# A change to a kernel

A Trainium2 kernel in raw Bass. Each change is traced through the code before it is run; then its result is given, and at the end why.

## The inputs

From the reference program:

~~~python
kernel_name = 'mk_seq_postln_d2_jaxref_r8_93d863'
~~~

The reference program's inputs, by name, type and shape:

~~~text
L0_attn_x: float32 [16, 512, 128]
L0_attn_Wq: float32 [128, 128]
L0_attn_Wk: float32 [128, 128]
L0_attn_Wv: float32 [256, 128]
L0_attn_Wg: float32 [256, 128]
L0_attn_Wo: float32 [128, 256]
L0_attn_g_norm_w: float32 [64]
L0_ffn_router_kernel_DE: float32 [128, 8]
L0_ffn_kernel_gating_EDF: float32 [8, 128, 256]
L0_ffn_kernel_up_EDF: float32 [8, 128, 256]
L0_ffn_kernel_down_EFD: float32 [8, 256, 128]
L1_attn_Wq: float32 [8, 16, 16]
L1_attn_Wk: float32 [8, 16, 16]
L1_attn_Wv: float32 [8, 16, 16]
L1_attn_W1: float32 [128, 128]
L1_attn_W2: float32 [128, 128]
L1_attn_gn_w: float32 [128]
L1_attn_gn_b: float32 [128]
L1_ffn_Wg: float32 [128, 8]
L1_ffn_W1: float32 [8, 128, 512]
L1_ffn_W3: float32 [8, 128, 512]
L1_ffn_W2: float32 [8, 512, 128]
~~~

## The kernel

This version passes the check below. Parts that the changes do not touch are left out, as marked.

~~~python
import concourse.bass as bass
from concourse import mybir
from contextlib import ExitStack
P = 128
SEQS, T, D = 16, 512, 128
CH = T // P
TILES = SEQS * CH
TOKENS = SEQS * T
E, TOPK = 8, 2
ROWS = 256
STEPS = TOKENS * TOPK // ROWS + E - 1
EARLY = 11
SURE = (EARLY * T * TOPK - E * (ROWS - 1) + ROWS - 1) // ROWS
EARLY_STEPS = EARLY * T * TOPK // ROWS + E - 1
REGION = TOKENS + ROWS
WIDE = D + 2
# ... lines 17 to 26 left out
U32 = mybir.dt.uint32
# ... lines 28 to 31 left out
    def __init__(self, n, half, odd, quarter=None, slot=None):
        self.n, self.half, self.odd, self.quarter, self.slot = n, half, odd, quarter, slot
# ... lines 34 to 41 left out
def wait_count(eng, sem, n):
    if isinstance(n, int) and n <= 0:
        return
    eng.wait_ge(sem, n)
class Chain:
# ... lines 47 to 49 left out
        self.eng, self.t, self.k = eng, t, 0
    def link(self, ins):
        self.k += 1
        ins.then_inc(self.sem, 1)
        self.eng.wait_ge(self.sem, self.t.n * self.per + self.k)
# ... lines 55 to 57 left out
def run_steps(eng, first, last, count, lags, body, between=(), unroll=2):
# ... lines 59 to 69 left out
def build(nc, x, x_T, w_proj, wo, gnorm, rope, router0, gate0, up0, down0,
# ... lines 71 to 78 left out
    with whole:
# ... lines 80 to 89 left out
        xres = keep("xres", [P, TILES, D])
        top_l = keep("top_l", [P, SEQS, TOPK * CH])
        logits = keep("logits", [P, TILES, E])
        w_top = keep("w_top", [P, SEQS, TOPK * CH])
        base = keep("base", [P, E])
        c_steps = keep("c_steps", [1, STEPS])
        c_place = keep("c_place", [P, TOPK, TILES])
# ... lines 97 to 112 left out
        sent_sems = [[whole.enter_context(nc.semaphore(f"sent{l}{i}")) for i in range(2)] for l in range(2)]
# ... lines 114 to 132 left out
        def wait_apart(eng, at=4):
            if eng is nc.gpsimd:
                return nc.gpsimd.tensor_tensor(mark[:, at:at + 1], c_half[0:1, 0:1], c_half[0:1, 0:1], ALU.add)
            return nc.vector.memset(mark[:, at:at + 1], 0.0)
        class InverseRoot:
            ROUNDS = 3
            LINKS = 2 + 3 * ROUNDS
            def __init__(self, name, sb, sem, n):
                self.half = sb(name + "_half", [P, n])
# ... lines 142 to 145 left out
            def compute(self, dve, v, t):
                L = self.chain.link
                self.chain.start(dve, t)
                nc.vector.tensor_scalar(self.half[:], v[:], -0.5, None, ALU.mult)
# ... lines 150 to 152 left out
                for _ in range(self.ROUNDS):
                    L(nc.vector.tensor_tensor(self.sq[:], self.y[:], self.y[:], ALU.mult))
                    L(nc.vector.tensor_tensor(self.sq[:], self.sq[:], self.half[:], ALU.mult))
# ... lines 156 to 158 left out
        class Norm:
# ... lines 160 to 188 left out
            def apply(self, act, r, to, t, done):
                act.wait_ge(self.inv, t.n + 1)
                for c in range(CH):
                    last = nc.scalar.activation(to[:, c, :], r[:, c, :], ACT.Identity, bias=self.bias[t.odd][:, c:c + 1],
                                                scale=self.rstd[t.odd][:, c:c + 1])
                last.then_inc(done, 1)
        class CenteredNorm:
# ... lines 196 to 221 left out
            def apply(self, act, r, to, t, done):
                act.wait_ge(self.inv, t.n + 1)
                for c in range(CH):
                    last = nc.scalar.activation(to[:, c, :], r[:, c, :], ACT.Copy, scale=self.rstd[t.odd][:, c:c + 1])
                last.then_inc(done, 1)
        class Router:
            def __init__(self, name, sb, sem, w_router, keep_logits):
                self.w, self.keep_logits = w_router, keep_logits
                self.dif = [sb(f"{name}_dif{i}", [P, CH]) for i in range(2)]
                self.th = [sb(f"{name}_th{i}", [P, CH]) for i in range(2)]
# ... lines 232 to 237 left out
                self.mi = sb(name + "_mi", [P, CH, 8], U32)
                self.ix = sb(name + "_ix", [P, TOPK, CH])
                self.pick = sb(name + "_pick", [P, TOPK * CH, E])
                self.picked = sb(name + "_picked", [P, CH, E], BF16)
                self.rows = sb(name + "_rows", [P, CH, E])
                self.rowk = sb(name + "_rowk", [P, TOPK * CH, E])
                self.dst = sb(name + "_dst", [P, TOPK * CH])
                self.idx = [sb(f"{name}_idx{i}", [P, TOPK * CH], U32) for i in range(2)]
# ... lines 246 to 251 left out
                self.ranks_mm = sem(name + "_ranks_mm")
                self.idx_there = sem(name + "_idx_there")
                self.x = [[sb(f"{name}_x{k}{i}", [P, CH, WIDE]) for i in range(2)] for k in range(TOPK)]
# ... lines 255 to 260 stand in the diff
                last.then_inc(self.tp, 1)
            def logits_mm(self, pe, bank, t):
                pe.wait_ge(self.xT_there, t.n + 1)
                wait_count(pe, self.idx_there, t.n)
# ... lines 265 to 268 left out
            def choose(self, dve, lg, t):
# ... lines 270 to 272 left out
                if self.keep_logits:
                    nc.vector.tensor_copy(logits[:, bass.ds(t.n * CH, CH), :], lg)
# ... lines 275 to 283 left out
                if self.keep_logits:
                    nc.vector.tensor_copy(top_l[:, bass.ds(t.n, 1), :].rearrange("p o (k c) -> p (o k) c", k=TOPK),
                                          self.mx[:, :, 0:TOPK].rearrange("p c k -> p k c"))
# ... lines 287 to 290 left out
                ch.link(nc.vector.tensor_copy(self.ix[:], self.mi[:, :, 0:TOPK].rearrange("p c k -> p k c")))
                ch.link(nc.vector.tensor_tensor(
                    self.pick[:], c_iota[:].unsqueeze(1).to_broadcast([P, TOPK * CH, E]),
                    self.ix[:].rearrange("p k c -> p (k c)").unsqueeze(2).to_broadcast([P, TOPK * CH, E]),
# ... lines 295 to 312 left out
            def rows_of(self, dve, bank, t):
# ... lines 314 to 319 left out
                nc.vector.tensor_tensor(base[:], bank[:, CH * E:CH * E + E], base[:], ALU.add)
                for k in range(TOPK):
                    last = nc.vector.tensor_tensor(self.rowk[:, k * CH:(k + 1) * CH, :],
                                                   self.pick[:, k * CH:(k + 1) * CH, :], self.rows[:], ALU.mult)
                ch.link(last)
                ch.link(nc.vector.tensor_reduce(self.dst[:], self.rowk[:], AX.X, ALU.add))
                ch.end()
                nc.vector.tensor_copy(self.idx[t.odd][:], self.dst[:]).then_inc(self.idx_there, 1)
            def clear_weights(self, pool):
                for k in range(TOPK):
                    for i in range(2):
                        nc.gpsimd.memset(self.x[k][i][:, :, D + 1:WIDE], 0.0).then_inc(self.cleared, 1)
                pool.wait_ge(self.cleared, 2 * TOPK)
            def tanh_of(self, act, t):
                act.wait_ge(self.dif_there, t.n + 1)
# ... lines 335 to 355 stand in the diff
                    pool.wait_ge(self.copied, t.n + 1)
                    pool.wait_ge(self.places, TOPK * t.n + TOPK)
                if pace:
                    pool.wait_ge(pace, count)
                if q == 0 or pace:
                    wait_apart(pool, 5 + 2 * q + t.odd)
                for j in (2 * q, 2 * q + 1):
# ... lines 363 to 369 stand in the diff
                self.cnt_i, self.til_i = sb("t_cnt_i", [P, E], I32), sb("t_til_i", [P, E], I32)
                self.free_i = sb("t_free_i", [1, E], I32)
                self.past, self.past_n = sb("t_past", [1, STEPS, E]), sb("t_past_n", [1, STEPS, E])
                self.ex, self.exc, self.before, self.rowf = (
                    sb("t_" + n, [1, STEPS]) for n in ("ex", "exc", "before", "rowf"))
                self.free, self.filled = sem("t_free"), sem("t_filled")
                self.chain = Chain(sem("t_chain"))
            def fill(self, sp):
                sp.dma_start(scattered[E * REGION:, :], spare[E * ROWS:, :]).then_inc(self.filled, 16)
                sp.wait_ge(self.free, 1)
                for e in range(E):
                    row = sp.value_load(self.free_i[0:1, e:e + 1], min_val=0, max_val=E * REGION - ROWS)
                    sp.dma_start(scattered[bass.ds(row, ROWS), :], spare[e * ROWS:(e + 1) * ROWS, :]
# ... lines 383 to 422 left out
        SCATTERS = 16 * TOPK * CH
        def retention0():
            ph = ExitStack()
            with ph:
                def sb(name, shape, dt=F32):
                    return ph.enter_context(nc.sbuf_tensor("a_" + name, shape, dt))
# ... lines 429 to 461 left out
                norm = Norm("n", sb, sem)
# ... lines 463 to 466 left out
                T0, T1, U, O = psum[0:4]
# ... lines 468 to 494 left out
                consts = [(c_causal, causal), (c_iota, iota_e), (c_region, region0), (c_steps, iota_s), (c_place, place)]
                @block.sync
                def _(sp):
                    def load(t):
                        wait_count(sp, x_there, t.n - 1)
                        sp.dma_start(xT[t.odd][:], x_T[bass.ds(t.n, 1)].rearrange("b d t -> d (b t)")
                                     ).then_inc(s_x[t.odd], 16)
                    def body(ts):
# ... lines 503 to 505 left out
                        if isinstance(ts[0].n, int) and ts[0].n == 0:
# ... lines 507 to 513 left out
                        if isinstance(ts[0].n, int) and 1 <= ts[0].n <= 4:
                            q = ts[0].n - 1
                            sp.dma_start(xres[:, q * 16:(q + 1) * 16, :],
                                         x_seq[:, q * 4:(q + 1) * 4].rearrange("p b c d -> p (b c) d")
                                         ).then_inc(s_xr, 16)
                        if isinstance(ts[0].n, int) and 2 <= ts[0].n < 2 + E:
# ... lines 520 to 523 left out
                def _(pool):
# ... lines 525 to 531 left out
                    def body(ts):
                        z, _, b, c, d, e, f = ts
                        if f and not (isinstance(f.n, int) and f.n >= SEQS - 5):
# ... lines 535 to 557 left out
                    for i in range(2):
                        pool.wait_ge(router.sent[i], SCATTERS * SEQS // 2)
                @block.scalar
                def _(act):
                    def turned_logits(d):
                        act.wait_ge(lgT_mm, d.n + 1)
                        wait_count(act, router.lg_mm, d.n)
                        nc.scalar.copy(lgT[:], T1[:, 0:P]).then_inc(lgT_there, 1)
                    def body(ts):
# ... lines 567 to 571 left out
                        if z:
                            act.wait_ge(s_x[z.odd], z.half * 16 + 16)
                            wait_count(act, g_mm, z.n - 1)
                            nc.scalar.copy(x_hi[z.odd][:], xT[z.odd][:]).then_inc(x_hi_there, 1)
                        if c and not b:
                            act.wait_ge(ogT_mm, c.n + 1)
                            nc.scalar.copy(ogT[:], TT).then_inc(ogT_ev, 1)
                        if d:
                            wait_count(act, router.sent[d.odd], SCATTERS * d.half)
                            wait_count(act, x1_kept, d.n - 1)
                            norm.apply(act, r, x1[d.odd][:, :, 0:D], d, x1_there)
                        if a:
                            act.wait_ge(v_mm, a.n + 1)
                            nc.scalar.copy(v[a.odd][:], B01.rearrange("p b (c n) -> p (b c) n", c=2)).then_inc(v_ev, 1)
# ... lines 586 to 590 left out
                        if d:
                            act.wait_ge(router.tp, d.n + 1)
                            nc.scalar.copy(router.xT[:], T0).then_inc(router.xT_there, 1)
# ... lines 594 to 596 left out
                            nc.scalar.copy(xres[:, bass.ds(d.n * CH, CH), :], x1[d.odd][:, :, 0:D]).then_inc(x1_kept, 1)
# ... lines 598 to 605 left out
                        if c and b:
                            act.wait_ge(ogT_mm, c.n + 1)
                            nc.scalar.copy(ogT[:], TT).then_inc(ogT_ev, 1)
# ... lines 609 to 614 left out
                    nc.scalar.copy(w_hi[:], w_raw[:]).then_inc(w_hi_there, 1)
                    run_steps(act, last, last, SEQS, lags, body)
                @block.vector
                def _(dve):
# ... lines 619 to 651 left out
                    def body(ts):
# ... lines 653 to 659 left out
                        if d:
# ... lines 661 to 664 left out
                            nc.vector.tensor_tensor(r[:], T0.rearrange("p (c d) -> p c d", c=CH),
                                                    xres[:, bass.ds(d.n * CH, CH), :], ALU.add).then_inc(r_there, 1)
# ... lines 667 to 710 left out
                def _(pe):
# ... lines 712 to 767 left out
                    def body(ts):
# ... lines 769 to 804 left out
                        if b:
                            pe.wait_ge(kt_ev, b.n + 1)
                            if e:
                                pe.wait_ge(router.idx_there, e.n + 1)
# ... lines 809 to 838 left out
                        if d:
                            pe.wait_ge(lgT_there, d.n + 1)
                            wait_count(pe, router.idx_there, d.n)
# ... lines 842 to 849 left out
        def experts(layer):
# ... lines 851 to 854 left out
            with ph:
                def sb(name, shape, dt=F32):
                    return ph.enter_context(nc.sbuf_tensor(f"e{layer}_" + name, shape, dt))
# ... lines 858 to 860 left out
                idx = [sb(f"idx{i}", [P, ROWS // P], U32) for i in range(4)]
# ... lines 862 to 883 left out
                at_there, idx_there, wt_there = sem("at_there"), sem("idx_there"), sem("wt_there")
                wt = sb("wt", [P, STEPS, ROWS // P])
                s_lx, s_ex, s_dif, s_th = sem("lx"), sem("ex_there"), sem("dif"), sem("th")
# ... lines 887 to 909 left out
                def _(pool):
                    def body(ts):
                        d = ts[0]
                        if d:
                            pool.wait_ge(idx_there, d.n + 1)
# ... lines 915 to 917 left out
                            for i in range(ROWS // P):
                                nc.gpsimd.indirect_dma_start(
                                    out=expert_out, out_offset=bass.IndirectOffsetOnAxis(
                                        ap=idx[d.slot][:, i:i + 1], axis=0),
                                    in_=ysb[d.slot][:, i, :], in_offset=None).then_inc(st[d.slot], 16)
# ... lines 923 to 926 left out
                def _(act):
                    def body(ts):
                        _, b, c = ts[:3]
                        if b:
# ... lines 931 to 935 left out
                            nc.scalar.copy(x_hi[b.slot][:], TP[b.odd][:, 0:ROWS]).then_inc(x_hi_there, 1)
# ... lines 937 to 944 left out
                        if d:
# ... lines 946 to 948 left out
                            nc.scalar.copy(idx[d.slot][:], at[:, bass.ds(d.n, 1), :].rearrange("p o r -> p (o r)")).then_inc(idx_there, 1)
                            if layer:
                                act.wait_ge(wt_there, d.n + 1)
                                for i in range(ROWS // P):
                                    last_i = nc.scalar.activation(
                                        ysb[d.slot][:, i, :], YB[d.odd][:, i * D:(i + 1) * D], ACT.Copy,
                                        scale=wt[:, bass.ds(d.n, 1), i:i + 1].rearrange("p o i -> p (o i)"))
                                last_i.then_inc(y_there, 1)
                            else:
                                nc.scalar.copy(ysb[d.slot][:], YB[d.odd][:, 0:ROWS].rearrange("p (r d) -> p r d", d=D)
# ... lines 959 to 972 left out
                def _(dve):
# ... lines 974 to 995 left out
                    def body(ts):
                        _, b, c, _ = ts
                        if b:
                            e = dve.value_load(t_ex[0:1, bass.ds(b.n, 1)], min_val=0, max_val=E - 1)
                            dve.wait_ge(ld[b.slot], b.quarter * 16 + 16)
                            nc.vector.tensor_copy(at[:, bass.ds(b.n, 1), :].rearrange("p o r -> p (o r)"), xg[b.slot][:, :, D:D + 1].rearrange("p r o -> p (r o)")
                                                  ).then_inc(at_there, 1)
                            if layer:
                                nc.vector.tensor_copy(wt[:, bass.ds(b.n, 1), :].rearrange("p o r -> p (o r)"),
                                                      xg[b.slot][:, :, D + 1:WIDE].rearrange("p r o -> p (r o)")
                                                      ).then_inc(wt_there, 1)
                            dve.wait_ge(w_hi_there, b.n + 1)
                            nc.vector.tensor_tensor(
                                w_lo[b.slot][:], w_gu[:, bass.ds(e, 1), :, 0:F].rearrange("p o g f -> p (o g) f"),
# ... lines 1010 to 1022 left out
                def _(pe):
                    pe.wait_ge((s_wx0, s_wx1)[layer], 16 * 3 * E)
                    def body(ts):
# ... lines 1026 to 1045 left out
                        if d:
                            e = pe.value_load(t_ex[0:1, bass.ds(d.n, 1)], min_val=0, max_val=E - 1)
                            pe.wait_ge(h_there, PAIRS * d.n + PAIRS)
                            wait_count(pe, y_there, d.n - 1)
                            for i in range(ROWS // P):
                                for f in range(FC):
                                    mm = nc.tensor.matmul(YB[d.odd][:, i * D:(i + 1) * D],
                                                          h[d.slot][:, f, i * P:(i + 1) * P],
                                                          w_dn[:, bass.ds(e, 1), f, :].rearrange("p o d -> p (o d)"),
# ... lines 1055 to 1057 left out
        class Combine:
            def __init__(self, sb, sem, slots):
                self.slots = slots
                self.wt = [sb(f"cw{i}", [P, TOPK * CH]) for i in range(slots)]
                self.y = [sb(f"cy{i}", [P, TOPK * CH, D]) for i in range(slots)]
                self.r = [sb(f"cr{i}", [P, CH, D]) for i in range(slots)]
                self.norm = CenteredNorm("cn", sb, sem)
# ... lines 1065 to 1070 left out
            def round(self, t):
                return t.quarter if self.slots == 4 else t.half
            def weights(self, dve, t):
                wait_count(dve, self.used, t.n + 1 - self.slots)
                nc.vector.tensor_copy(self.wt[self.slot(t)][:],
                                      w_top[:, bass.ds(t.n, 1), :].rearrange("p o n -> p (o n)")
                                      ).then_inc(self.wt_there, 1)
            def load(self, sp, t):
                wait_count(sp, self.used, t.n + 1 - self.slots)
                for k in range(TOPK):
                    sp.dma_start(self.y[self.slot(t)][:, k * CH:(k + 1) * CH, :],
                                 results[:, bass.ds(t.n + k * SEQS, 1)].rearrange("p o c d -> p (o c) d")
                                 ).then_inc(self.got[self.slot(t)], 16)
            def wait_loaded(self, eng, t):
                eng.wait_ge(self.got[self.slot(t)], 16 * TOPK * self.round(t) + 16 * TOPK)
                eng.wait_ge(self.wt_there, t.n + 1)
            def sum(self, dve, t):
# ... lines 1088 to 1090 left out
                for c in range(CH):
                    last = nc.vector.scalar_tensor_tensor(
                        r[:, c, :], y[:, c, :], w[:, c:c + 1],
                        xres[:, bass.ds(t.n * CH + c, 1), :].rearrange("p o d -> p (o d)"), ALU.mult, ALU.add)
# ... lines 1095 to 1097 left out
            def add_second(self, dve, t):
                self.sum_second(dve, t)
                self.norm.statistics(dve, self.r[self.slot(t)], t)
# ... lines 1101 to 1107 left out
        class SplitTables:
            def __init__(self, sb, over, sem):
                def row(name, n, dt=F32):
                    return sb("t_" + name, [1, n], dt)
                self.one = sb("t_one", [P, 2 * E])
                self.cnt, self.ful, self.cum, self.top_, self.bot = (sb("t_" + n, [P, E]) for n in ("cnt", "ful", "cum", "top", "bot"))
                self.cnt_i, self.ful_i = sb("t_cnt_i", [P, E], I32), sb("t_ful_i", [P, E], I32)
                self.done = sb("t_done", [P, E])
# ... lines 1116 to 1122 stand in the diff
                self.chain = Chain(sem("t_chain"))
            def spare_tiles(self, sp):
                sp.dma_start(scattered[E * REGION:, :], spare[E * ROWS:, :]).then_inc(self.filled, 16)
            def fill(self, sp):
                sp.wait_ge(self.free, 1)
                for e in range(E):
                    row = sp.value_load(self.free_i[0:1, e:e + 1], min_val=0, max_val=E * REGION - ROWS)
                    sp.dma_start(scattered[bass.ds(row, ROWS), :], spare[e * ROWS:(e + 1) * ROWS, :]
# ... lines 1131 to 1138 left out
            def first(self, dve):
                L = self.chain.link
                self.chain.start(dve, Turn(0, 0, 0))
                k = slice(0, SURE)
# ... lines 1143 to 1149 left out
                nc.vector.tensor_tensor(past, c_steps[:, k].unsqueeze(2).to_broadcast([1, SURE, E]),
                                        cum[0:1, :].unsqueeze(1).to_broadcast([1, SURE, E]), ALU.is_ge)
                L(nc.vector.tensor_scalar(self.done[:], self.done[:], float(SURE), 0.0, ALU.add, ALU.max))
                nc.vector.tensor_tensor(self.done[:], self.done[:], ful[:], ALU.min)
                nc.vector.tensor_reduce(ex, past, AX.X, ALU.add)
                L(nc.vector.tensor_tensor(past_n, past, ful[0:1, :].unsqueeze(1).to_broadcast([1, SURE, E]), ALU.mult))
# ... lines 1156 to 1175 left out
            def second_steps(self):
                n = STEPS - SURE
                past, past_n = (a[:].rearrange("o (s e) -> o s e", e=2 * E) for a in (self.past2, self.past2_n))
                return n, slice(SURE, STEPS), past, past_n
# ... lines 1180 to 1196 left out
        def second_layer():
            ph = ExitStack()
            with ph:
                places = dict(early_places)
                def sb(name, shape, dt=F32):
                    places[name] = (nc.sbuf_base + 31) // 32 * 32
                    return ph.enter_context(nc.sbuf_tensor("b_" + name, shape, dt))
                def over(name, shape, where, dt=F32, skip=0):
                    return nc.alloc_sbuf_tensor_at(name, shape, dt, offset=places[where] + skip)
# ... lines 1206 to 1220 left out
                S = sb("S", [P, CH - 1, P])
# ... lines 1222 to 1226 left out
                sgT = [sb(f"sgT{i}", [P, T]) for i in range(2)]
                oT = sb("oT", [P, T])
                r = sb("r", [P, CH, D])
# ... lines 1230 to 1236 stand in the diff
                B = psum[4:8]
                LG, RK = U[:, 384:384 + CH * E], U[:, 416:416 + CH * E + E]
                VB = O[:, 0:CH * H1]
# ... lines 1240 to 1242 left out
                idx = [sb(f"e_idx{i}", [P, ROWS // P], U32) for i in range(4)]
                xg = [sb(f"e_xg{i}", [P, ROWS // P, WIDE]) for i in range(4)]
                x_hi = [sb(f"e_x_hi{i}", [P, ROWS], F32R) for i in range(RING)]
                x_lo = [sb("e_x_lo0", [P, ROWS], F32R), over("e_x_lo1", [P, ROWS], "wq", F32R), over("e_x_lo2", [P, ROWS], "wvT", F32R)]
                w_hi = [over(f"e_w_hi{i}", [P, 2, F1], on, F32R) for i, on in enumerate(("cy0", "cr0", "tq"))]
                w_lo = [over(f"e_w_lo{i}", [P, 2, F1], on, F32R) for i, on in enumerate(("cy1", "xb0", "qx0"))]
                sgl = [over(f"e_sgl{i}", [P, 2, ROWS], on) for i, on in enumerate(("cn_sq", "xT0"))]
                h = [over(f"e_h{i}", [P, FC, ROWS], on, skip=at_) for i, (on, at_) in enumerate((("sT0", 0), ("sT0", 4096), ("sT1", 0)))]
                ysb = [over(f"e_ysb{i}", [P, ROWS // P, D], "sT1", skip=4096 + 1024 * i) for i in range(4)]
                y4 = [over(f"f_y{i}", [P, TOPK * CH, D], on) for i, on in enumerate(("qr0", "kT0", "qx1", "sgT0"))]
                r4 = [over(f"f_r{i}", [P, CH, D], on) for i, on in enumerate(("oc", "osq", "yb", "oT"))]
                x4 = [over(f"f_x{i}", [P, CH, D], on) for i, on in enumerate(("r", "r_xT", "xT1", "n_sq"))]
# ... lines 1255 to 1270 left out
                y_mm, r_there, x3_there, x3_kept = sem("y_mm"), sem("r_there"), sem("x3_there"), sem("x3_kept")
# ... lines 1272 to 1310 left out
                def _(sp):
                    def load_tile(n):
                        if n == 0:
                            sp.wait_ge(tables.there, 2)
                            sp.wait_ge(router.sent[0], SCATTERS * ((EARLY + 1) // 2))
                            sp.wait_ge(router.sent[1], SCATTERS * (EARLY // 2))
                        if n == SURE:
                            sp.wait_ge(tables.there, 4)
                            sp.wait_ge(tables.filled, 16 * (E + 1))
                            for i in range(2):
                                sp.wait_ge(router.sent[i], SCATTERS * SEQS // 2)
                        wait_count(sp, e_x_ev, n - 3)
                        row = sp.value_load(t_row[0:1, n:n + 1], min_val=0, max_val=E * REGION + (SPARE - E - 1) * ROWS)
                        sp.dma_start(xg[n % 4][:], scattered[bass.ds(row, ROWS), :].rearrange("(p r) d -> p r d", p=P)
                                     ).then_inc(e_ld[n % 4], 16)
                    def load_results(g):
                        a = f_turns(g)[0]
                        if a:
# ... lines 1329 to 1333 left out
                            for k in range(TOPK):
                                sp.dma_start(y4[a.slot][:, k * CH:(k + 1) * CH, :],
                                             results[:, bass.ds(a.n + k * SEQS, 1)].rearrange("p o c d -> p (o c) d")
# ... lines 1337 to 1354 left out
                def _(pool):
                    for i in range(2):
                        nc.gpsimd.memset(vz[i][:], 0.0).then_inc(zero_there, 1)
                    norm.set_up(pool)
                    comb.norm.set_up(pool)
                    f_norm.set_up(pool)
                    def unit(u):
                        n = u - 5
                        if 0 <= n < STEPS:
                            pool.wait_ge(e_idx_there, n + 1)
                            pool.wait_ge(e_y_there, n + 1)
                            for i in range(ROWS // P):
                                nc.gpsimd.indirect_dma_start(
                                    out=expert_out, out_offset=bass.IndirectOffsetOnAxis(
                                        ap=idx[n % 4][:, i:i + 1], axis=0),
                                    in_=ysb[n % 4][:, i, :], in_offset=None).then_inc(e_st[n % 4], 16)
                    def paced(y, a, b, c1, c2, d, e):
                        if e:
                            router.scatter_pair(pool, e, 0)
                            if d:
                                router.scatter_pair(pool, e, 1, router.lg_mm, d.n + 1)
                            else:
                                router.scatter_pair(pool, e, 1)
                            if b:
                                router.scatter_pair(pool, e, 2, sT_there, 4 * b.n + 4)
                            else:
                                router.scatter_pair(pool, e, 2)
                        if y:
                            comb.norm.power(pool, y)
                        if c2:
                            norm.power(pool, c2)
                        if e:
                            if c1:
                                router.scatter_pair(pool, e, 3, ex_mm, c1.n + 1)
                            else:
                                router.scatter_pair(pool, e, 3)
                    def step(s, fill):
                        _, y, a, b, c1, c2, d, e = turns(s, lags + [7])
                        if y or a or b:
# ... lines 1394 to 1406 stand in the diff
                            fill(3)
                        if d:
                            router.put_places(pool, d)
# ... lines 1410 to 1427 left out
                    for i in range(2):
                        pool.wait_ge(router.sent[i], SCATTERS * SEQS // 2)
# ... lines 1430 to 1432 left out
                def _(act):
                    act.wait_ge(wv_mm, 1)
                    nc.scalar.copy(w_v[:], B[0][:, 0:P]).then_inc(wv_there, 1)
                    act.wait_ge(w2_mm, 1)
                    nc.scalar.copy(w_2[:], B[1][:, 0:P]).then_inc(w2_there, 1)
                    nc.scalar.activation(w_2g[:], B[1][:, 0:P], ACT.Copy, scale=g_w[:, 0:1]).then_inc(w2_there, 1)
                    act.wait_ge(gb_mm, 1)
                    nc.scalar.copy(gb_hi[:], B[2][0:1, 0:D]).then_inc(gb_hi_there, 1)
                    act.wait_ge(zero_there, 2)
                    def unit(u):
                        b, c, d = u, u - 2, u - 5
                        if b < STEPS:
# ... lines 1445 to 1451 left out
                            if b == SURE:
# ... lines 1453 to 1455 left out
                            nc.scalar.copy(w_hi[b % RING][:], w_gu[:, bass.ds(e, 1), :, :].rearrange(
                                "p o g f -> p (o g) f")).then_inc(e_w_hi_there, 1)
                            act.wait_ge(e_x_mm, b + 1)
                            nc.scalar.copy(x_hi[b % RING][:], tp_bank(b)[:, 0:ROWS]).then_inc(e_x_hi_there, 1)
# ... lines 1460 to 1467 left out
                        if 0 <= d < STEPS:
# ... lines 1469 to 1471 left out
                            nc.scalar.copy(idx[d % 4][:], at[:, d:d + 1, :].rearrange("p o r -> p (o r)")).then_inc(e_idx_there, 1)
# ... lines 1473 to 1490 left out
                    def step(s, fill):
                        _, y, a, b, c1, c2, d = turns(s)
                        if c2 and not b:
                            norm.squares(act, r, c2, r_there)
                            fill(1)
                        if d:
                            act.wait_ge(router.tp, d.n + 1)
                            nc.scalar.copy(router.xT[:], T0[:, :]).then_inc(router.xT_there, 1)
                        if a:
                            act.wait_ge(xT_mm, a.n + 1)
                            nc.scalar.copy(xT[a.odd][:], T0[:, :]).then_inc(xT_ev, 1)
# ... lines 1502 to 1508 stand in the diff
                        if 0 <= s - CENTRING - 1 < E:
                            centre_weights(s - CENTRING - 1)
                        if b:
                            act.wait_ge(g_mm, b.n + 1)
# ... lines 1513 to 1521 stand in the diff
                            act.wait_ge(root.chain.sem, InverseRoot.LINKS * c1.n + InverseRoot.LINKS)
                            wait_count(act, ex_mm, c1.n)
                            nc.scalar.copy(yb[:].rearrange("p (n d) -> p n d", d=DH1),
                                           root.y[:].unsqueeze(2).to_broadcast([P, CH * H1, DH1])).then_inc(yb_there, 1)
                        if y:
                            comb.norm.squares(act, comb.r[y.odd], y, comb.used)
                        if c2 and b:
                            norm.squares(act, r, c2, r_there)
                        if a:
# ... lines 1531 to 1537 left out
                            nc.scalar.copy(vz[a.odd][:].rearrange("p c g k d -> p (c g) k d")[:, :, 0:3:2, :],
                                           B[2][:].rearrange("p (n k d) -> p n k d", k=2, d=DH1)).then_inc(v_ev, 1)
                            act.wait_ge(kt_mm, a.n + 1)
                            nc.scalar.copy(kt[:], B[3][:, 0:(CH - 1) * P].rearrange("p (c k) -> p c k", c=CH - 1)
                                           ).then_inc(kt_ev, 1)
                        if b:
# ... lines 1544 to 1548 left out
                            wait_count(act, oT_there, b.n)
                            nc.scalar.copy(oc[:], O[:, :]).then_inc(oc_there, 1)
                        else:
                            fill(3)
# ... lines 1553 to 1561 stand in the diff
                            comb.norm.apply(act, comb.r[y.odd], xb[y.odd], y, x2_there)
                        fill(4)
                    def closing(g):
                        _, _, c, d, f = f_turns(g)
# ... lines 1566 to 1574 left out
                        if f:
                            act.wait_ge(f_front_there, f.n + 1)
                            act.wait_ge(f_back_there, f.n + 1)
                            act.dma_start(out_seq[:, bass.ds(f.n, 1)].rearrange("p b c d -> p (b c) d"),
# ... lines 1579 to 1595 left out
                def _(dve):
                    def masked_scores(b, half):
                        dve.wait_ge(sc_mm, 2 * b.n + half + 1)
                        for g in range(2):
                            nc.vector.tensor_tensor(
                                sT[half][:, 2 * g:2 * g + 2, :, :].rearrange("p g n t -> p (g n) t"),
                                pairs[2 + g].rearrange("p g (n t) -> p (g n) t", n=4),
                                c_causal[:].unsqueeze(1).to_broadcast([P, 8, P]), ALU.mult).then_inc(sT_there, 1)
                    def residual(c2):
                        dve.wait_ge(y_mm, c2.n + 1)
                        dve.wait_ge(x2_kept, c2.n + 1)
                        wait_count(dve, x3_there, c2.n)
                        nc.vector.tensor_tensor(r[:], T0[:].rearrange("p (c d) -> p c d", c=CH),
                                                xres[:, bass.ds(c2.n * CH, CH), :], ALU.add).then_inc(r_there, 1)
                    def unit(u):
                        b, c = u, u - 2
                        if b < STEPS:
# ... lines 1613 to 1619 left out
                            if b == SURE:
# ... lines 1621 to 1625 left out
                            nc.vector.tensor_copy(wt[:, b:b + 1, :].rearrange("p o r -> p (o r)"),
                                                  xg[b % 4][:, :, D + 1:WIDE].rearrange("p r o -> p (r o)")
                                                  ).then_inc(e_wt_there, 1)
                            dve.wait_ge(e_w_hi_there, b + 1)
                            nc.vector.tensor_tensor(
                                w_lo[b % RING][:], w_gu[:, bass.ds(e, 1), :, :].rearrange("p o g f -> p (o g) f"),
# ... lines 1632 to 1690 left out
                    def closing(g):
                        _, b, _, d, _ = f_turns(g)
                        if b:
                            dve.wait_ge(f_got[b.slot], 16 * TOPK * b.quarter + 16 * TOPK)
                            wait_count(dve, f_front_there, b.n - 3)
                            nc.vector.tensor_tensor(r4[b.slot][:], y4[b.slot][:, 0:CH, :], xres[:, bass.ds(b.n * CH, CH), :],
# ... lines 1697 to 1734 left out
                def _(pe):
# ... lines 1736 to 1742 left out
                    def scores(b, half):
                        for cc in range(2):
                            c = 2 * half + cc
# ... lines 1746 to 1771 left out
                    def project_out(c2):
                        pe.wait_ge(oT_there, c2.n + 1)
                        pe.wait_ge(sg_there, c2.n + 1)
                        nc.tensor.matmul(T0[:].rearrange("p (c d) -> p c d", c=CH), ones_r[:],
                                         gb_hi[:].unsqueeze(1).to_broadcast([1, CH, D]), start=True, stop=False,
                                         skip_group_check=True)
                        nc.tensor.matmul(T0[:].rearrange("p (c d) -> p c d", c=CH), ones_r[:],
                                         gb_lo[:].unsqueeze(1).to_broadcast([1, CH, D]), start=False, stop=False,
                                         skip_group_check=True)
                        for i in range(CH):
                            nc.tensor.matmul(T0[:, i * D:(i + 1) * D], sgT[c2.odd][:, i * P:(i + 1) * P], w_2[:],
                                             start=False, stop=False, skip_group_check=True)
                            mm = nc.tensor.matmul(T0[:, i * D:(i + 1) * D], oT[:, i * P:(i + 1) * P], w_2g[:],
                                                  start=False, stop=True, skip_group_check=True)
                        mm.then_inc(y_mm, 1)
                    def unit(u):
# ... lines 1788 to 1800 left out
                        if 0 <= c < STEPS:
                            if c == ALONE:
                                pe.wait_ge(router.idx_there, SEQS)
# ... lines 1804 to 1817 left out
                        if 0 <= d < STEPS:
# ... lines 1819 to 1825 left out
                            if d == SURE:
# ... lines 1827 to 1830 left out
                            for i in range(ROWS // P):
                                for f in range(FC):
                                    mm = nc.tensor.matmul(y_bank(d)[:, i * D:(i + 1) * D],
                                                          h[d % RING][:, f, i * P:(i + 1) * P],
                                                          w_dn[:, bass.ds(e, 1), f, :].rearrange("p o d -> p (o d)"),
                                                          start=(f == 0), stop=(f == FC - 1))
                            mm.then_inc(e_y_mm, 1)
                    def step(s, fill):
                        _, _, a, b, c1, c2, d = turns(s)
                        if b:
# ... lines 1841 to 1848 left out
                            wait_count(pe, router.idx_there, b.n - 3)
# ... lines 1850 to 1852 left out
                            wait_count(pe, r_there, c2.n)
                            project_out(c2)
                            fill(1)
                            pe.wait_ge(r_there, c2.n + 1)
# ... lines 1857 to 1863 stand in the diff
                            for i in range(CH):
                                mm = nc.tensor.matmul(VB[:, i * H1:(i + 1) * H1], osq[:, i * P:(i + 1) * P], m_head[:],
                                                      start=True, stop=True)
                            mm.then_inc(var_mm, 1)
                        if not b:
                            fill(2)
                        if a:
# ... lines 1871 to 1876 left out
                            for j in range(CH):
                                mm = nc.tensor.transpose(T0[:, j * P:(j + 1) * P], xb[a.odd][:, j, :], c_ident[:])
# ... lines 1879 to 1959 left out
def constants():
# ... lines 1961 to 1965 left out
    half = DK0 // 2
# ... lines 1967 to 1969 left out
    cos = np.cos(ang).T[j % half]
    sin = np.sin(ang).T[j % half] * np.where(j < half, -1.0, 1.0)[:, None]
# ... lines 1972 to 1991 left out
    place = np.arange(TOPK)[None, :, None] * TOKENS + tile // CH * T + hd[:, None, None] * CH + tile % CH
    spare = np.zeros((SPARE * ROWS, WIDE))
    spare[:, D] = RESULTS + np.arange(SPARE * ROWS)
    ins |= {"place": place, "spare": spare}
# ... lines 1996 to 2039 left out
~~~

## The check

Each version is built for the chip and then run in the instruction-level simulator with its race detector on. The run must end, and the outputs must be finite and agree with the reference within bounds. A version can fail by a data race, a semaphore race, a deadlock, NaN or inf, wrong values, a read of memory that it has not written, or a refusal by the build. The simulator fills memory that was never written with NaN and refuses most reads of bytes that still belong to an earlier tile.

## Change 1, to the kernel above

~~~diff
--- before.py
+++ after.py
@@ -255,6 +255,12 @@
                 self.places = sem(name + "_places")
                 self.copied = sem(name + "_copied")
                 self.sent = sent_sems[0 if keep_logits else 1]
+                self.late = {}
+            def copy_of(self, k, t):
+                return self.late[t.n][k] if isinstance(t.n, int) and t.n in self.late else self.x[k][t.odd]
+            def wait_free(self, eng, t):
+                if not isinstance(t.n, int) or t.n not in self.late:
+                    wait_count(eng, self.sent[t.odd], SCATTERS * t.half)
             def transposes(self, pe, bank, xb, t):
                 for c in range(CH):
                     last = nc.tensor.transpose(bank[:, c * P:(c + 1) * P], xb[:, c, :], c_ident[:])
@@ -335,21 +341,21 @@
                 wait_count(act, self.places, TOPK * (t.n - 1))
                 nc.scalar.activation(self.th[t.odd][:], self.dif[t.odd][:], ACT.Tanh, scale=0.5).then_inc(self.th_there, 1)
             def put_places(self, pool, t):
-                wait_count(pool, self.sent[t.odd], SCATTERS * t.half)
+                self.wait_free(pool, t)
                 if not self.keep_logits:
                     pool.wait_ge(self.th_there, t.n + 1)
                     wait_apart(pool, t.odd)
                 for k in range(TOPK):
-                    place = nc.gpsimd.tensor_copy(self.x[k][t.odd][:, :, D:D + 1].rearrange("p c o -> p (c o)"),
+                    place = nc.gpsimd.tensor_copy(self.copy_of(k, t)[:, :, D:D + 1].rearrange("p c o -> p (c o)"),
                                                   c_place[:, k:k + 1, bass.ds(t.n * CH, CH)].rearrange("p o c -> p (o c)"))
                     if not self.keep_logits:
                         place = nc.gpsimd.tensor_scalar(
-                            self.x[k][t.odd][:, :, D + 1:WIDE].rearrange("p c o -> p (c o)"), self.th[t.odd][:],
+                            self.copy_of(k, t)[:, :, D + 1:WIDE].rearrange("p c o -> p (c o)"), self.th[t.odd][:],
                             (0.5, -0.5)[k], 0.5, ALU.mult, ALU.add)
                     place.then_inc(self.places, 1)
             def copy_rows(self, act, t, there):
                 act.wait_ge(there, t.n + 1)
-                nc.scalar.copy(self.x[1][t.odd][:, :, 0:D], self.x[0][t.odd][:, :, 0:D]).then_inc(self.copied, 1)
+                nc.scalar.copy(self.copy_of(1, t)[:, :, 0:D], self.copy_of(0, t)[:, :, 0:D]).then_inc(self.copied, 1)
             def scatter_pair(self, pool, t, q, pace=None, count=0):
                 if q == 0:
                     pool.wait_ge(self.idx_there, t.n + 1)
@@ -363,7 +369,7 @@
                     nc.gpsimd.indirect_dma_start(
                         out=scattered[0:E * REGION, :],
                         out_offset=bass.IndirectOffsetOnAxis(ap=self.idx[t.odd][:, j:j + 1], axis=0),
-                        in_=self.x[j // CH][t.odd][:, j % CH, :], in_offset=None).then_inc(self.sent[t.odd], 16)
+                        in_=self.copy_of(j // CH, t)[:, j % CH, :], in_offset=None).then_inc(self.sent[t.odd], 16)
         class Tiles:
             def __init__(self, sb, sem):
                 self.cnt, self.til, self.one, self.cum = (sb("t_" + n, [P, E]) for n in ("cnt", "til", "one", "cum"))
@@ -1116,7 +1122,7 @@
                 self.n2, self.cum2, self.first2, self.w2 = (sb("t_" + n, [P, 2 * E]) for n in ("n2", "cum2", "first2", "w2"))
                 self.free_i = row("free_i", E, I32)
                 self.past, self.past_n = (over("t_" + n, [1, SURE * E], "cy0", skip=2048 * i) for i, n in enumerate(("past", "past_n")))
-                self.past2, self.past2_n = (over("t_" + n, [1, (STEPS - SURE) * 2 * E], "qr0", skip=2304 * i)
+                self.past2, self.past2_n = (over("t_" + n, [1, (STEPS - SURE) * 2 * E], "sgT0", skip=2176 * i)
                                             for i, n in enumerate(("past2", "past2_n")))
                 self.ex, self.exc, self.before, self.rowf = (row(n, STEPS) for n in ("ex", "exc", "before", "rowf"))
                 self.free, self.filled, self.there = sem("t_free"), sem("t_filled"), sem("t_there")
@@ -1230,7 +1236,8 @@
                 comb = Combine(sb, sem, 2)
                 norm = CenteredNorm("n", sb, sem)
                 router = Router("r", sb, sem, w_r, False)
-                x3 = router.x[0]
+                router.late = {14: [over("x14", [P, CH, WIDE], "qr0"), over("x14c", [P, CH, WIDE], "vz0")],
+                               15: [over("x15", [P, CH, WIDE], "kT0"), over("x15c", [P, CH, WIDE], "vz1")]}
                 tables = SplitTables(sb, over, sem)
                 mean_w = sb("mean_w", [P, E, F1 // P])
                 T0, T1, U, O = psum[0:4]
@@ -1394,13 +1401,10 @@
                             paced(y, a, b, c1, c2, d, e)
                             fill(1)
                         else:
-                            for q in range(2):
-                                if e:
-                                    router.scatter_pair(pool, e, q)
                             if c2:
                                 norm.power(pool, c2)
                             fill(1)
-                            for q in range(2, 4):
+                            for q in range(4):
                                 if e:
                                     router.scatter_pair(pool, e, q)
                             fill(2)
@@ -1502,7 +1506,7 @@
                             nc.scalar.copy(xres[:, bass.ds(a.n * CH, CH), :], xb[a.odd][:]).then_inc(x2_kept, 1)
                         if d:
                             act.wait_ge(x3_there, d.n + 1)
-                            nc.scalar.copy(xres[:, bass.ds(d.n * CH, CH), :], x3[d.odd][:, :, 0:D]).then_inc(x3_kept, 1)
+                            nc.scalar.copy(xres[:, bass.ds(d.n * CH, CH), :], router.copy_of(0, d)[:, :, 0:D]).then_inc(x3_kept, 1)
                             router.copy_rows(act, d, x3_there)
                         if 0 <= s - CENTRING < E:
                             sum_weights(s - CENTRING)
@@ -1513,9 +1517,9 @@
                             wait_count(act, y_mm, b.n - 1)
                             nc.scalar.activation(sgT[b.odd][:], T1[:, :], ACT.Silu).then_inc(sg_there, 1)
                         if c2 and not b:
-                            wait_count(act, router.sent[c2.odd], SCATTERS * c2.half)
+                            router.wait_free(act, c2)
                             wait_count(act, x3_kept, c2.n - 1)
-                            norm.apply(act, r, x3[c2.odd][:, :, 0:D], c2, x3_there)
+                            norm.apply(act, r, router.copy_of(0, c2)[:, :, 0:D], c2, x3_there)
                         if not b:
                             fill(2)
                         if c1:
@@ -1553,9 +1557,9 @@
                         if d:
                             router.tanh_of(act, d)
                         if c2 and b:
-                            wait_count(act, router.sent[c2.odd], SCATTERS * c2.half)
+                            router.wait_free(act, c2)
                             wait_count(act, x3_kept, c2.n - 1)
-                            norm.apply(act, r, x3[c2.odd][:, :, 0:D], c2, x3_there)
+                            norm.apply(act, r, router.copy_of(0, c2)[:, :, 0:D], c2, x3_there)
                         if y:
                             wait_count(act, xT_mm, y.n - 1)
                             wait_count(act, x2_kept, y.n - 1)
@@ -1857,7 +1861,7 @@
                         if d:
                             pe.wait_ge(x3_there, d.n + 1)
                             wait_count(pe, r_there, d.n + 1)
-                            router.transposes(pe, T0, x3[d.odd][:, :, 0:D], d)
+                            router.transposes(pe, T0, router.copy_of(0, d)[:, :, 0:D], d)
                         if c1:
                             pe.wait_ge(sq_there, c1.n + 1)
                             pe.wait_ge(oc_there, c1.n + 1)
~~~

### Trace

1. The hunks, in order.
 - Router gains `late`, `copy_of` and `wait_free`, which touch the choice of x buffer and `sent[t.odd]`.
 - `put_places`, `copy_rows` and `scatter_pair` use `copy_of`, and `put_places` uses `wait_free`.
 - SplitTables: `past2` and `past2_n` move from `qr0` (step 2304) to `sgT0` (step 2176).
 - second_layer: the `x3` alias goes. Turns 14 and 15 get buffers over `qr0`, `vz0`, `kT0` and `vz1`.
 - Pool step without y, a or b: all four scatter pairs now follow `norm.power` and `fill(1)`.
 - ACT and PE reach x3 through `copy_of`, and ACT waits through `wait_free`.

2. Lags. PE at b waits `router.idx_there` for b.n-3, and e has lag 7. If that is the turn e of the same step, e.n = b.n-4, so b has lag 3. In order, c1, c2, d and e have lags 4, 5, 6 and 7. Turn 14 is then c2 at s=19, d at 20 and e at 21, and turn 15 is one step later. b ends at s=18.

3. Does `copy_of` pick the same buffer everywhere? It needs an int `t.n`. Turns 14 and 15 reach c2 only where b is absent, so those steps are peeled and hold real numbers. The residual copy, transposes, places, weights, row copy and scatter all go through `copy_of`. `retention0` keeps `late = {}` and its old buffers. This is consistent.

4. Are all bytes of the late buffers written before the scatter? `norm.apply` writes columns 0..127 of copy 0, and `copy_rows` writes them for copy 1. `put_places` writes column 128 of both, then column 129 since `keep_logits` is False. `scatter_pair` at q 0 waits for `copied` t.n+1 and `places` 2*t.n+2. For turn 14 these are 15 and 30. Nothing is left unwritten.

5. Sizes. CH*WIDE*4 = 4*130*4 = 2080 bytes. A 2048-byte `qr0` or `kT0` would spill 32 bytes into its neighbour. `y4` already lays 4096 bytes on both names. The neighbours' allocations are left out. If they are the odd twins, can the spill meet turn 15's scores? ACT's `norm.apply` for 14 waits `inv`, which follows `r_there`, then `y_mm` of `project_out(14)`. PE issues that at s=19, after its b=15 work at s=18, and the Trainium skill's TensorE page has matmuls start and complete in program order. The q and k reads are complete by then.

6. `vz0` and `vz1`. The last vz reads belong to b=14 and b=15. `x14c` is first written at d=14, s=20, after `x3_there` of 14, hence after `y_mm` 15. The same chain covers `x15` and `x15c` a step later. The one-time zeros in vz are not needed again. This closes if O is accumulated in b, as `oc` copied under `if b` indicates.

7. Tables. SURE = (11264-2040+255)//256 = 37 and STEPS = 64+7 = 71, so 34*16*4 = 2176 bytes per table. The step 2176 fits exactly. The pair ends at 4352 bytes, so over `sgT0`, `sgT1` and 256 bytes of `oT`, on partition 0. The last readers of sgT and oT are `project_out(15)` at s=20. The second table needs base after turn 15's ranks, at s=21. `y4[3]` and `r4[3]` share these names but only hold data after the expert results exist. The old place could have overwritten x14 before its scatter finished.

8. Expert overlays during s=19..22. They stand on cy0, cr0, tq, cy1, xb0, qx0, cn_sq, xT0, sT0, sT1, wq and wvT. None names qr0, kT0, vz0 or vz1. Whether `e_w_lo2` on `qx0` reaches qr0 depends on allocation lines left out.

9. Pool order. Could scatters after `fill(1)` deadlock? Pairs 2 and 3 were already after `fill(1)`, and tile 37 needs every pair, so that constraint existed before. `norm.power(14)` depends on squares of r, not on scatter 12. ACT formerly waited for scatter 12 before applying 14; that wait is now absent. The ring closes nowhere new.

10. `sent` counts. SCATTERS = 16*8 = 128. Turn 12's writes wait `sent[0]` 768, which covers turns 0..10. Turn 14 formerly waited 896. Now turns 12 and 14 may both be incrementing `sent[0]`. Does any printed wait take an intermediate value? `load_tile(0)` waits 128*6 and 128*5, reached before turns 12 and 11 can scatter. Every later printed wait is the full 1024. No ambiguous threshold is printed.

11. What else did the removed wait protect? `self.idx[t.odd]`: turn 14 rewrites `idx[0]`, which turn 12's scatters read. Earlier, ACT's wait for 896 preceded x3_there, the transposes, the logits, `choose` and `rows_of(14)`. Now that route is open. The printed tail of `rows_of` is `ch.end()` followed by the `tensor_copy` to idx, with no wait for `sent`. Lines 314 to 319, its head, are left out and could hold one. Nothing else printed makes DVE see 896. This stays open: a data race if the head has no wait, safe if it has one.

12. `th[0]` for turn 14: ACT waits `places` 26, so turn 12's pool reads are done. `idx_there` still paces `logits_mm`. Both close.

13. Weighing. Late buffers, tables, counts and pool order close on printed lines. The riskiest access is DVE's rewrite of `idx[0]` at turn 14 against turn 12's indirect DMAs, and its deciding head is unseen. No printed line establishes a failure, so the forecast leans to a pass, with a data race as the main alternative.

Verdict before the run: it passes the check (chance of passing: 62 in 100).

### Result

The version failed with a data race.

~~~text
RaceCondition: Single-core race (core 0)
WRITE(b_r_idx0) without proper synchronization with prior op READ(b_r_idx0) that updates sent10 to 784, but this WRITE only waited on sent10 >= 768.
Prior Instruction I-15554 :  PL DMACopy out=[dt.float32@scattered_set:[[130, 67584], [1, 130]]] in=[dt.float32@b_r_x00_set:[[520, 128], [1, 130]], dt.uint32@b_r_idx0_set:[[8, 128], [1, 1]], R[Pool_last_index_15552]] queue=qPoolDynamic mode=Copy oob_is_err=True cce_op=AluOpType.bypass single_packet=False ant_dge_precooked=False  update:S[sent10]+=16
Current Instruction I-21322 : DVE TensorCopy wait:S[b_r_chain2]>=45 out=[dt.uint32@b_r_idx0_set:[[8, 128], [1, 8]]] in=[dt.float32@b_r_dst_set:[[8, 128], [1, 8]]]  update:S[b_r_idx_there]++1
~~~

## Trying a fix

Step 11 found this. `b_r_idx0` is `idx[0]`; the 784 belongs to turn 12's first scatter, 768 + 16, and DVE's write knows only 768. DVE must see `sent[0]` at 128*7 = 896 before turn 14's write, and `sent[1]` at 896 before turn 15's.

~~~diff
--- before.py
+++ after.py
@@ -331,4 +331,6 @@
                 ch.link(nc.vector.tensor_reduce(self.dst[:], self.rowk[:], AX.X, ALU.add))
                 ch.end()
+                if isinstance(t.n, int) and t.n in self.late:
+                    dve.wait_ge(self.sent[t.odd], SCATTERS * t.half)
                 nc.vector.tensor_copy(self.idx[t.odd][:], self.dst[:]).then_inc(self.idx_there, 1)
             def clear_weights(self, pool):
~~~

The wait covers every scatter that reads the old indices, and turn 14's own increments follow it through `idx_there`, so 896 is unambiguous. ACT's former wait already stood ahead of this write, before `norm.apply`, so a new deadlock is unlikely. The late buffers, including the 32-byte spills past 2048-byte names, and the moved tables stay in place. A fault in an overlay whose allocation is left out could still show, which is the main risk. Chance of passing: 79 in 100.

The patched version passed the check.

The run bears out the cause for turn 14, the only write that the message reports. The wait for turn 15 follows from the same reading of the code, and neither wait was tried alone. The patched version was not run on a chip. The patch cures the fault: DVE now waits for the scatters that read the old indices. It gives up part of the overlap, since DVE's later work also waits there; index tiles in `late` for these turns could avoid that. The late x buffers, moved tables and Pool order stay.

## Why change 1 failed

The rule behind the message is that an engine's write to a tile, an index tile included, must be ordered after the completion of every earlier DMA that reads it. Before the change, ACT's wait ahead of `norm.apply` carried that order through `x3_there`, transposes, logits and ranks to DVE. The Trainium skill's DMA page makes the full semaphore count the proof of completion. An overwrite before the indices are consumed would misplace rows; chip harm is unclear.

The trace in hindsight. Step 11 found the exact pair. Step 13 then set it aside with "No printed line establishes a failure" and forecast a pass, leaving room for an unseen wait on `sent` in `rows_of`. The printed lines pointed the other way: the tail of `rows_of` had no such wait, and `late` held two x copies and no index buffer. The removed wait already covered `idx` through the chain to DVE, so the passing kernel had no need of a second one. Step 13 is also wrong that the late buffers "close on printed lines": steps 5, 6 and 8 had left conditions that rest on left-out lines.

Step 10 is right that the counts of `load_tile(0)` are "reached before turns 12 and 11 can scatter": Pool waits for 768 on `sent[0]` in `put_places` of turn 12 and for 640 on `sent[1]` in that of turn 11. Its sentence "Every later printed wait is the full 1024" is false: ACT and Pool still wait for 768 on `sent[1]` for turn 13, through `wait_free`. That value is unambiguous too, since turn 13 scatters only after it, and turn 15 after turn 13. The patched version leaves these waits unchanged.

To carry over. When a change gives some turns new buffers and skips a completion wait for them, list every buffer the skipped wait protected, including the index tile of an indirect DMA that another engine rewrites. Each must be replaced too, or stay ordered by another wait, new or already there.
